# A change to a kernel

A Trainium2 kernel in raw Bass. Each change is traced through the code before it is run; then its result is given, and at the end why.

## The inputs

From the reference program:

~~~python
kernel_name = 'mk_prb_d1_jaxref_r4_d2ff12'
_drawn_inputs = setup_inputs
def setup_inputs(seed: int=0):
    np.random.seed(seed)
    _w = jnp.asarray
    def _L0_attn_setup():
        import jax, jax.numpy as jnp
        import numpy as np
        B, S, E, H = (2, 512, 256, 16)
        D = E // H
        NEG_INF = -1e+30
        def alibi_slopes(n_head):
            return jnp.asarray([2.0 ** (-8.0 * (i + 1) / n_head) for i in range(n_head)], dtype=jnp.float32)
        key = jax.random.key(seed)
        ks = jax.random.split(key, 5)
        scale = 0.02
        return {'x': jax.random.normal(ks[0], (B, S, E), dtype=jnp.float32), 'W_kqv': jax.random.normal(ks[1], (E, 3 * E), dtype=jnp.float32) * scale, 'b_kqv': jnp.zeros((3 * E,), dtype=jnp.float32), 'W_proj': jax.random.normal(ks[2], (E, E), dtype=jnp.float32) * scale, 'b_proj': jnp.zeros((E,), dtype=jnp.float32), 'slopes': alibi_slopes(H)}
    _L0_attn_in = _L0_attn_setup()
    def _L0_ffn_setup():
        import jax, jax.numpy as jnp
        import numpy as np
        key = jax.random.key(seed)
        k0, k1, k2, k3 = jax.random.split(key, 4)
        B, S, D, F, E = (8, 512, 256, 512, 8)
        x = jax.random.normal(k0, (B, S, D), dtype=jnp.float32)
        Wg = jax.random.normal(k1, (D, E), dtype=jnp.float32) * 0.02
        W1 = jax.random.normal(k2, (E, D, F), dtype=jnp.float32) * 0.02
        W2 = jax.random.normal(k3, (E, F, D), dtype=jnp.float32) * 0.02
        return {'x': x, 'Wg': Wg, 'W1': W1, 'W2': W2}
    _L0_ffn_in = _L0_ffn_setup()
    _d = {'L0_attn_x': _L0_attn_in['x'], 'L0_attn_W_kqv': _L0_attn_in['W_kqv'], 'L0_attn_b_kqv': _L0_attn_in['b_kqv'], 'L0_attn_W_proj': _L0_attn_in['W_proj'], 'L0_attn_b_proj': _L0_attn_in['b_proj'], 'L0_attn_slopes': _L0_attn_in['slopes'], 'L0_ffn_Wg': _L0_ffn_in['Wg'], 'L0_ffn_W1': _L0_ffn_in['W1'], 'L0_ffn_W2': _L0_ffn_in['W2']}
    _x0 = _d['L0_attn_x']
    _d['L0_attn_x'] = jax.random.normal(jax.random.fold_in(jax.random.key(seed), 1), (8, 512, 256), dtype=_x0.dtype)
    del _x0
    return _d
def setup_inputs(seed=0):
    import zlib
    import numpy as np
    out = dict(_drawn_inputs(seed))
    spreads = {'L0_attn_b_kqv': (0.0, 0.278), 'L0_attn_b_proj': (0.0, 0.1)}
    factors = {'L0_ffn_Wg': 4.0, 'L0_ffn_W1': 3.803, 'L0_ffn_W2': 3.721, 'L0_attn_slopes': 2.909}
    for name, (base, spread) in spreads.items():
        noise = np.random.default_rng([zlib.crc32(name.encode()), seed]).standard_normal(out[name].shape)
        drawn = base * np.exp(spread * noise) if base else spread * noise
        out[name] = jnp.asarray(drawn.astype(out[name].dtype))
    for name, factor in factors.items():
        out[name] = (out[name] * factor).astype(out[name].dtype)
    return out
~~~

## The kernel

This version passes the check below. Parts that the changes do not touch are left out, as marked.

~~~python
from contextlib import ExitStack
import concourse.bass as bass
from concourse import mybir
F32, F16, BF16 = mybir.dt.float32, mybir.dt.float16, mybir.dt.bfloat16
I32, U32 = mybir.dt.int32, mybir.dt.uint32
ALU = mybir.AluOpType
ACT = mybir.ActivationFunctionType
AX = mybir.AxisListType.X
P = 128
B, S, E, H, D = 8, 512, 256, 16, 16
T = B * S
NT = T // P
TB = S // P
EC = E // P
X, FF = 8, 512
FC = FF // P
CAP = T // X
SLOTS = 8
AHEAD = 6
TILES = NT + X
HG = 4
NG = H // HG
NP = H // 2
WS = 256.0
WQ = 16.0
SCORE = 1.0 / (4.0 * WQ * WQ)
POS = 32.0
SHIFT = 32768.0
NEG = -1e30 / SCORE
FAR_Q = -60000.0
EPS = 1e-5
HALF = 64
R_DATA = 3
BLOCKS = 3
ROWS = BLOCKS * D
R_SHIFT = R_DATA + ROWS
R_FREE = R_SHIFT + 2
QROWS = ROWS + 2
FARS = HALF - R_FREE
FAR = -(-S // (2 * FARS + 1))
MID = 256
VW = D + 1
ROW = 2 * E + 4
BITS = 30
ROUTED = 4
SCATTERS = ((5, 4), (6, 4))
YN = NG + 1
NO_TOKEN = 1 << 20
UNITS = [((0, 3),), ((1, 3),), ((0, 2), (0, 0)), ((1, 2), (1, 0)), ((0, 1), (1, 1))]
NU = len(UNITS)
PIECES = [(0, (0,)), (1, (0,)), (0, (1, 3)), (1, (1, 3)), (None, (2,))]
PARTS = [(c, j) for c in range(2) for j in range(len(PIECES))]
NSJ = len(PARTS)
SLOTS_ROW = NSJ * NG
LEAD = 10
STEPS = [(0, u) for u in (1, 8, 15, 22, 29, 36)] + [(n, u) for n in range(1, ROUTED) for u in (2, 8, 14)]
at_slot = lambda n, u: (n + u // SLOTS_ROW, u % SLOTS_ROW // NSJ, u % NSJ)
COUNT_AT = {at_slot(n, u): it for it, (n, u) in enumerate(STEPS)}
TOTAL_AT = {at_slot(n, u + 5): it for it, (n, u) in enumerate(STEPS)}
TAKE_AT = {at_slot(n, u + 6): it for it, (n, u) in enumerate(STEPS)}
assert 2 * len(STEPS) == BITS
UNITS_BY = lambda n, u: min((n * SLOTS_ROW + u + LEAD) // 2, NU * NG * (B - 1))
UNITS_AT = lambda n, u: range(UNITS_BY(n, u) if n + u else 0, UNITS_BY(n, u + 1))
TURN = SLOTS_ROW - LEAD + 1
PROJECT = {(2, 2): (0, (0, 1)), (2, 3): (0, (2, 3)), (2, 5): (1, (0, 1)), (2, 6): (1, (2, 3)),
           (2, 8): (2, (0, 1)), (2, 9): (2, (2, 3)), (3, 3): (3, (0, 1)), (3, 4): (3, (2, 3))}
RESIDUAL = {(2, 4): 0, (2, 7): 1, (3, 0): 2, (3, 5): 3}
W_AT = (0, 512, 1024, 896)
W_ALL = 1280
PIECES_AT = {3: (0,), 6: (1, 2, 3)}
NQ = 4
def layer(nc, x, w_kqv, b_kqv, w_proj, b_proj, slopes, wg, w1, w2, out):
    x_t = x.rearrange("b (t p) e -> b p t e", p=P)
    qk_d = [nc.dram_tensor(f"{n}_parts", [B, 2, r, NP * S], F16, kind="Internal").ap() for n, r in (("k", ROWS), ("q", QROWS))]
    xa_d = nc.dram_tensor("x_plus_attention", [T, E], F32, kind="Internal").ap()
    ws_d = nc.dram_tensor("expert_parts", [X, P, 2, 2, 1024], F16, kind="Internal").ap()
    xs_d = nc.dram_tensor("sorted_rows", [TILES * P, ROW // 2], I32, kind="Internal").ap()
    out_rows = out.rearrange("b s e -> (b s) e")
    xa_t = xa_d.rearrange("(b t p) e -> b p t e", p=P, t=TB)
    with ExitStack() as ctx:
        def sb(name, shape, dt):
            return ctx.enter_context(nc.sbuf_tensor(name, shape, dt))
        def sem(name):
            return ctx.enter_context(nc.semaphore(name))
        def sems(name, n=2):
            return [sem(f"{name}{i}") for i in range(n)]
        ps = ctx.enter_context(nc.psum_tensor("ps", [P, 8, 512], F32))
# ... lines 88 to 100 left out
        sno = sb("sno", [P, TILES, X], F32)
        iot = sb("iot", [P, TILES * X], I32)
        tok = sb("tok", [P, NT], I32)
        w_h = sb("w_h", [P, EC, 3 * E + X], F16)
        w_l = sb("w_l", [P, EC, 3 * E + X], F16)
        bqk = sb("bqk", [P, 4], F32)
        wp = sb("wp", [P, NG, E], F32)
        sl = sb("sl", [P, 7, H], F32)
        slb = sb("slb", [P, 3, H], F16)
        qs = sb("qs", [P, 2, 2, NP, S], F16)
        ks = sb("ks", [P, 2, NP, S], F16)
        pr_all = sb("pr_all", [P, 8, W_ALL], F32)
        vt = sb("vt", [P, B, TB, H, VW], F32)
        xnp = sb("xnp", [P, NT, ROW], F16)
        ysb = sb("ysb", [P, 2, S], F32)
        yt = sb("yt", [P, S // 32, 32], F32)
        rec = sb("rec", [P, S // 32], F32)
        rec_wide = sb("rec_wide", [P, S], F32)
        yn = sb("yn", [P, YN, S], F32)
        xr = sb("xr", [P, TB, E], F32)
        mx = sb("mx", [P, 2, 2, NP, TB], F32)
        cc = sb("cc", [HALF, 2, P], F16)
        w_low = sb("w_low", [P, 2, 512], F16)
        lg = sb("lg", [P, NT, X], F32)
        pe8 = sb("pe8", [P, NT, X], F32)
        pr = sb("pr", [P, X, NT], F32)
        thr8 = sb("thr8", [P, X], F32)
# ... lines 128 to 137 left out
        prt = rr[0][:, :, :].rearrange("p e t -> p (e t)")
        third = rr[1][:, :, :].bitcast(BF16)[:, :, 0:NT]
        prt_e = prt.rearrange("p (e t) -> p e t", e=X)
        pos = sb("pos", [P, NT], I32)
        ecmp = sb("ecmp", [P, TILES, X], F32)
        eidf = sb("eidf", [P, TILES], F32)
        place = sb("place", [P, SLOTS], F32)
        codes = sb("codes", [P, TILES // SLOTS], I32)
        bvs = w_low[:, :, :].rearrange("p a b -> p (a b)").bitcast(F32)[:, 0:NG * 32].rearrange("p (g c) -> p g c", g=NG)
        posi = rec_wide[:, :].bitcast(I32)
        c_rows = ysb[:, 0, :].bitcast(F16)[:, 0:S]
        K_POS, K_ONES = slice(0, 3), slice(32, 34)
        K_FAR, Q_FAR = slice(64, 64 + 2 * FARS), slice(96, 96 + 2 * FARS)
        wk_f = yn[:, :, :].rearrange("p a b -> p (a b)")[:, 0:EC * (3 * E + X)].rearrange("p (k c) -> p k c", k=EC)
        flat = pr_all[:, :, :].rearrange("p a b -> p (a b)")
        at = [0]
        def cut(n_bytes, dt, pattern=None, **dims):
            n = n_bytes // 4
            v = flat[:, at[0]:at[0] + n]
            at[0] += n
            assert at[0] <= 8 * W_ALL
            v = v if dt == F32 else v.bitcast(dt)
            return v.rearrange(pattern, **dims) if pattern else v
        xin = [cut(4096, F32, "p (t e) -> p t e", t=TB) for _ in range(3)]
        xn = cut(4096, F32, "p (t e) -> p t e", t=TB)
# ... lines 163 to 189 left out
        dve_step = sem("dve_step")
# ... lines 191 to 197 left out
        qk_made, hi_made, lo_made = sem("qk_made"), sem("hi_made"), sem("lo_made")
        parts_out = [sems(f"parts_out{p}_", 4) for p in range(2)]
        v_made, v_used = sem("v_made"), sem("v_used")
        we_in, we_hi, we_lo, we_out = sems("we_in"), sem("we_hi"), sem("we_lo"), sems("we_out")
        sl_made, al_made, rows_in = sem("sl_made"), sem("al_made"), sems("rows_in", 3)
        lg_made, exp8, pr_made = sem("lg_made"), sem("exp8"), sem("pr_made")
        grp_in = [sems(f"grp_in{p}_", NG) for p in range(2)]
        xr_in, xa_out = sem("xr_in"), sem("xa_out")
        sm_made, max_made = sem("sm_made"), sem("max_made")
        ct_made, c_made, c_in = sem("ct_made"), sem("c_made"), sems("c_in")
        s_made, exp_made, sel_made = sem("s_made"), sem("exp_made"), sem("sel_made")
        y_zero, y_made, y_copied, y_normal = sem("y_zero"), sem("y_made"), sem("y_copied"), sem("y_normal")
        pj_made, xadd_made = sem("pj_made"), sem("xadd_made")
        cnt_made, tot_made = sem("cnt_made"), sem("tot_made")
        rt_dve, rt_pe = sem("rt_dve"), sem("rt_pe")
        pos_made, scattered, list_init, w1_in, w2_in = sem("pos_made"), sem("scattered"), sem("list_init"), sem("w1_in"), sem("w2_in")
        xs_in, tt_made, xT_made, h_made, hg_made, hh_made, hl_made, o_made, ob_made = (
            sems("xs_in", SLOTS), sem("tt_made"), sem("xT_made"), sem("h_made"), sem("hg_made"), sem("hh_made"),
            sem("hl_made"), sem("o_made"), sem("ob_made"))
        xg_in, ob_out = sems("xg_in", SLOTS), sems("ob_out", SLOTS)
        rec_made = sem("rec_made")
        consts = sem("consts")
        apart = sem("apart")
        zrows_in, bvs_zero, bias_made, wp_made = sem("zrows_in"), sem("bvs_zero"), sem("bias_made"), sem("wp_made")
        zeros, marks_read, tot_read = sem("zeros"), sem("marks_read"), sem("tot_read")
        prt_made, thr_made = sem("prt_made"), sem("thr_made")
        block = ctx.enter_context(nc.Block())
        def after(eng, signal, value):
            if not isinstance(value, int) or value > 0:
                eng.wait_ge(signal, value)
        def wait_apart(eng, signal, value):
            eng.wait_ge(signal, value)
            eng.sem_inc(apart, 1)
        def halves(st, rows):
            return [st[HALF * e + rows.start:HALF * e + rows.stop] for e in range(2)]
        @block.sync
        def _(sp):
# ... lines 235 to 246 left out
            for j in range(HG):
                sp.dma_start(bvs[32 * j:32 * j + D, :, D], b_kqv[2 * E:3 * E].rearrange("(g j d) -> j d g", j=HG, d=D)[j],
                             allow_slow_non_contiguous=True).then_inc(cst_in, 16)
            sp.dma_start(wp[D:D + 1, 0, :], b_proj[None, :]).then_inc(cst_in, 16)
            def zero_rows():
                for p in range(2):
                    for e in range(2):
                        sp.dma_start(qs[HALF * e:HALF * (e + 1), p, 1 - e],
                                     empty[HALF * e:HALF * (e + 1), 0:S][:, None, :].broadcast_to([HALF, NP, S])
                                     ).then_inc(zeros, 16)
                sp.dma_start(qk_d[1][:, :, ROWS:QROWS, :].rearrange("b a r m -> (b a) (r m)"),
                             empty[0:2 * B, 0:S][:, None, :].broadcast_to([2 * B, 2 * NP, S])).then_inc(zrows_in, 16)
            def constant_rows():
                sp.wait_ge(consts, 1)
                sp.wait_ge(zeros, 64)
                def constants(dst, src):
                    n = dst.shape[0]
                    sp.dma_start(dst, c_rows[src][:, None, :].broadcast_to([n, dst.shape[1], S])).then_inc(rows_in[0], 16)
                for e in range(2):
                    r0 = HALF * e
# ... lines 267 to 272 left out
            def alibi_rows():
                sp.wait_ge(al_made, 2)
                for p in range(2):
                    sp.dma_start(qs[HALF:HALF + 3, p, 1], qs[0:3, 1, 0]).then_inc(rows_in[1], 16)
                sp.wait_ge(rows_in[1], 32)
                sp.dma_start(qs[0:3, 1, 0], qs[0:3, 0, 0]).then_inc(rows_in[2], 16)
            def load_group(n, g):
                p, cs = n % 2, slice(2 * g, 2 * g + 2)
                for e in range(2):
                    for dst, src in ((ks[HALF * e + R_DATA:HALF * e + R_SHIFT, p, cs], qk_d[0]),
                                     (qs[HALF * e + R_DATA:HALF * e + R_FREE, p, e, cs], qk_d[1])):
                        v = src[n, g // 2].rearrange("r (c e n) -> r e c n", e=2, n=S)
                        sp.dma_start(dst, v[:, e, 2 * (g % 2):2 * (g % 2) + 2, :]).then_inc(grp_in[p][g], 16)
            def store_parts(n, c):
                sp.wait_ge(lo_made, 4 * n + c + 1)
                both, again = ((0, 2), (1, 0))[c // 2]
                v = qk_d[c // 2][n, c % 2, :, :]
                sp.dma_start(v[both * D:(both + 2) * D].rearrange("(s d) (h n) -> (d h) s n", s=2, n=S),
                             pt[n % 2][c]).then_inc(parts_out[n % 2][c], 16)
                sp.dma_start(v[again * D:(again + 1) * D].rearrange("d (h n) -> (d h) n", n=S),
                             pt[n % 2][c][:, 0, :]).then_inc(parts_out[n % 2][c], 16)
            def load_x(n):
                sp.dma_start(xr[:, :, :], x_t[n]).then_inc(xr_in, 16)
# ... lines 296 to 315 left out
            def load_quarter(q):
                x_, a_, j = q // NQ, q % NQ // 2, q % 2
                after(sp, we_lo, q - 1)
                if a_ == 0:
                    sp.dma_start(wq[j], w1[x_, j * P:(j + 1) * P, :]).then_inc(we_in[j], 16)
                else:
                    sp.dma_start(wq[j].rearrange("p (k f) -> p k f", k=2),
                                 w2[x_, 2 * j * P:2 * (j + 1) * P, :]
                                 .rearrange("(k p) f -> p k f", p=P)).then_inc(we_in[j], 16)
            def store_quarter(q):
                x_, a_, j = q // NQ, q % NQ // 2, q % 2
                sp.wait_ge(we_lo, q + 1)
                for part in range(2):
                    sp.dma_start(ws_d[x_, :, part, a_, j * 512:(j + 1) * 512], wq_part[j][part]).then_inc(we_out[j], 16)
            def shift_rows(n):
                sp.wait_ge(c_made, n + 1)
                for e in range(2):
                    for r in range(2):
                        row = HALF * e + R_SHIFT + r
                        sp.dma_start(qs[row:row + 1, n % 2, e].rearrange("p c (t q) -> p (c t) q", q=P),
                                     cc[NP * TB * e:NP * TB * (e + 1), r, :]).then_inc(c_in[n % 2], 16)
            def store_sum(n):
                sp.wait_ge(xadd_made, TB * (n + 1))
                sp.dma_start(xa_t[n], xr[:, :, :]).then_inc(xa_out, 16)
            sp.wait_ge(v_made, NT)
            for q in range(2):
                load_quarter(q)
            for q in range(NQ):
                store_quarter(q)
                load_quarter(q + 2)
            shift_rows(0)
            for n in range(B):
                for g in range(NG):
                    q = NQ * (n + 1) + g
                    if NQ < q <= NQ * X:
                        store_quarter(q - 1)
                    if NQ * X > q + 1 and q > NQ:
                        load_quarter(q + 1)
                    if n == B - 1 and g == 0:
                        sp.wait_ge(scattered, 16 * NT)
                        for j in range(2):
                            sp.wait_ge(we_out[j], 32 * X * 2)
                        for a_ in range(2):
                            sp.dma_start(w1_sb[:, :, a_, :], ws_d[:, :, a_, 0, :].rearrange("x p w -> p x w")).then_inc(w1_in, 16)
                        sp.wait_ge(s_made, NSJ * NG * (B - 1))
                        sp.dma_start(w2_h, ws_d[:, :, 0, 1, :].rearrange("x p w -> p x w")).then_inc(w2_in, 16)
                        sp.dma_start(w2_l, ws_d[:, :, 1, 1, :].rearrange("x p w -> p x w")).then_inc(w2_in, 16)
                    if g == 3 and n < B - 1:
                        shift_rows(n + 1)
                    if g == 3 and n > 0:
                        store_sum(n - 1)
                        sp.wait_ge(xa_out, 16 * n)
                        load_x(n)
                    if n < B - 2:
                        sp.wait_ge(s_made, NSJ * (NG * n + g + 1))
                        load_group(n + 2, g)
            def load_tile(s, k, q):
                sp.dma_start(xs_sb[:, q, :].bitcast(I32), xs_d[bass.ds(s * P, P), :]).then_inc(xs_in[q], 16)
            sp.wait_ge(y_made, NG * B - 1)
            for q in range(SLOTS):
# ... lines 376 to 384 left out
        def _(pool):
            step = [0]
            def mark(ins):
                step[0] += 1
                ins.then_inc(pool_step, 1)
                pool.wait_ge(pool_step, step[0])
# ... lines 391 to 398 left out
            def halves_of_rows(n):
                pool.wait_ge(xn_made, n + 1)
                v = xnp[:, n * TB:(n + 1) * TB, :]
                mark(pool.tensor_copy(v[:, :, 0:E], xn))
                pool.tensor_tensor(v[:, :, E:2 * E], xn, v[:, :, 0:E], ALU.subtract).then_inc(xw_made, 1)
# ... lines 404 to 440 left out
            def ints(pattern, n, b0, out_ap, chan=0):
                mark(pool.iota(iot[:, 0:n], pattern=pattern, base=b0, channel_multiplier=chan))
                mark(pool.tensor_copy(out_ap, iot[:, 0:n]))
# ... lines 444 to 455 left out
            step[0] += SLOTS
            mark(pool.memset(empty[:, 2 * E:2 * E + 2].bitcast(I32), NO_TOKEN))
            pool.sem_inc(consts, 1)
            halves_of_rows(4)
            pool.wait_ge(sl_made, 1)
            for e in range(2):
                mark(pool.tensor_copy(qs[0:3, e, 0], sl[0:3, 6, :].rearrange("p (c e) -> p e c", e=2)[:, e][:, :, None]
                                      .broadcast_to([3, NP, S])))
            pool.sem_inc(al_made, 2)
            for n in range(5, B):
                halves_of_rows(n)
            def expert_low(q):
                j = q % 2
                pool.wait_ge(we_hi, q + 1)
                pool.tensor_tensor(wq_part[j][1], wq[j], wq_part[j][0], ALU.subtract).then_inc(we_lo, 1)
            def normalise(G):
                pool.wait_ge(rec_made, G + 1)
                if G >= YN:
                    pool.wait_ge(pj_made, TB * ((G - YN) // NG + 1))
                pool.tensor_tensor(yn[:, G % YN, :], ysb[:, G % 2, :], rec_wide[:, :], ALU.mult).then_inc(y_normal, 1)
            def scatter(t):
                pool.indirect_dma_start(out=xs_d, out_offset=bass.IndirectOffsetOnAxis(ap=pos[:, t:t + 1].bitcast(U32), axis=0),
                                        in_=xnp[:, t, :].bitcast(I32), in_offset=None).then_inc(scattered, 16)
            pool.wait_ge(bias_made, 1)
            for q in range(NQ):
                expert_low(q)
            pool.dma_start(xs_d.rearrange("(s p) c -> p s c", p=P),
                           empty[:, :].bitcast(I32)[:, None, :].broadcast_to([P, TILES, ROW // 2])).then_inc(list_init, 16)
            sent = 0
            for n in range(B):
# ... lines 486 to 488 left out
                for g in range(NG):
                    G = NG * n + g
                    for c in range(2):
                        pool.wait_ge(exp_made, NSJ * G + (c + 1) * len(PIECES))
                        h0 = HG * (g % 2) + 2 * c
                        for h in (h0, h0 + 1):
                            c0 = h * W_ALL if h < 7 else h * W_ALL + P - S
                            v = flat[:, c0:c0 + 3 * S].rearrange("p (t q) -> p t q", q=S)
                            v = v[:, :, 0:P] if h < 7 else v[:, :, S - P:S]
# ... lines 498 to 513 left out
            def tile_c(s, k, q):
                token = xs_sb[:, q, 2 * E:2 * E + 2].bitcast(U32)
                wait_apart(pool, xs_in[q], 16 * (k + 1))
                pool.indirect_dma_start(out=xg[:, q, :], out_offset=None, in_=xa_d,
                                        in_offset=bass.IndirectOffsetOnAxis(ap=token, axis=0),
                                        bounds_check=T - 1, oob_is_err=False).then_inc(xg_in[q], 16)
            def scatter_c(s, k, q):
                token = xs_sb[:, q, 2 * E:2 * E + 2].bitcast(U32)
                wait_apart(pool, ob_made, s + 1)
                pool.indirect_dma_start(out=out_rows, out_offset=bass.IndirectOffsetOnAxis(ap=token, axis=0),
                                        in_=ob[:, q, :], in_offset=None,
                                        bounds_check=T - 1, oob_is_err=False).then_inc(ob_out[q], 16)
# ... lines 526 to 541 left out
        def _(act):
            def root(n):
                act.wait_ge(stats, n + 1)
                act.activation(std[:, :], mv[:, :, 1], ACT.Sqrt, bias=epst[:, 0:1]).then_inc(std_made, 1)
            def take_rows(n):
                act.wait_ge(t_made, n + 1)
                after(act, v_made, 4 * (n - 1))
                for a_ in range(2):
                    act.activation(xt[n % 2][:, a_].rearrange("p k n -> p (k n)"), bank[a_].bitcast(F16),
                                   ACT.Copy).then_inc(t_used, 1)
# ... lines 552 to 567 left out
            for n in range(B):
                def hi(c):
                    act.wait_ge(qk_made, 4 * n + c + 1)
                    after(act, parts_out[n % 2][c], 32 * (n // 2))
                    act.activation(pt[n % 2][c][:, 0, :], bank[2 + c], ACT.Identity, bias=bqk[:, c:c + 1]).then_inc(hi_made, 1)
# ... lines 573 to 575 left out
                for c in range(4):
                    hi(c)
                    if n < B - 1 and c == 2:
                        take_rows(n + 1)
                if n < B - 2:
# ... lines 581 to 588 left out
            def expert_high(q):
                j = q % 2
                act.wait_ge(we_in[j], 16 * (q // 2 + 1))
                after(act, we_out[j], 32 * (q // 2))
                act.activation(wq_part[j][0], wq[j], ACT.Copy, scale=WS)
                act.activation(wq[j], wq[j], ACT.Copy, scale=WS).then_inc(we_hi, 1)
            def copy_y(G):
                act.wait_ge(y_made, G + 1)
                after(act, y_normal, G - 1)
                act.activation(ysb[:, G % 2, :], bank[6], ACT.Copy).then_inc(y_copied, 1)
            for q in range(NQ):
                expert_high(q)
            for n in range(B):
                for g in range(NG):
                    G = NG * n + g
                    after(act, y_made, G - 1)
                    for k, (c, j) in enumerate(PARTS):
                        v = NSJ * G + k
                        h0, (e, ts) = HG * (g % 2) + 2 * c, PIECES[j]
                        src, c0 = bank[4 + v % 2], W_AT[ts[0]]
                        if e is None:
                            src, dst = src.rearrange("p (e n) -> p e n", e=2), pr_all[:, h0:h0 + 2, c0:c0 + S // 2]
                        else:
                            dst = pr_all[:, h0 + e, c0:c0 + S]
                        act.wait_ge(s_made, v + 1)
                        act.activation(dst, src, ACT.Exp, scale=SCORE).then_inc(exp_made, 1)
                        if k == 8 and G >= 1:
                            copy_y(G - 1)
                        if k == 5 and n < X - 1:
                            expert_high(NQ * (n + 1) + g)
            copy_y(NG * B - 1)
            def gelu(s, q):
                act.wait_ge(h_made, s + 1)
                after(act, hl_made, s - 1)
                act.activation(hg[:, q, :], bank[2 + q], ACT.Gelu, scale=1.0 / WS).then_inc(hg_made, 1)
                act.wait_ge(hg_made, s + 1)
                after(act, o_made, s - 1)
                act.activation(hh[:, q, 0, :], hg[:, q, :], ACT.Copy).then_inc(hh_made, 1)
            gelu(0, 0)
# ... lines 628 to 632 left out
        def _(dve):
            step = [0]
            def mark(ins):
                step[0] += 1
                ins.then_inc(dve_step, 1)
                dve.wait_ge(dve_step, step[0])
            def measure(n):
                dve.wait_ge(x_in[n % 3], 16 * (n // 3 + 1))
                for t in range(TB):
                    last = dve.bn_stats(bst[:, t, :], xin[n % 3][:, t, :])
                mark(last)
                after(dve, std_made, n)
                for t in range(TB):
                    last = dve.bn_aggr(mv[:, t, :], bst[:, t, :])
                last.then_inc(stats, 1)
            def normal_rows(n):
                dve.wait_ge(std_made, n + 1)
                mark(dve.reciprocal(rstd[:, :], std[:, :]))
                after(dve, xw_made, n)
                for t in range(TB):
                    last = dve.tensor_scalar(xn[:, t, :], xin[n % 3][:, t, :], mv[:, t, 0:1], rstd[:, t:t + 1],
                                             ALU.subtract, ALU.mult)
                last.then_inc(xn_made, 1)
                dve.wait_ge(xn_made, n + 1)
                dve.sem_inc(x_free, 1)
# ... lines 658 to 704 left out
            def row_max(n1, g, k):
                u = NU * (NG * n1 + g) + k
                dve.wait_ge(sm_made, u + 1)
                c0 = 0
                if k == NU - 1:
                    last = dve.tensor_reduce(mx[:, n1 % 2, :, 2 * g:2 * g + 2, 1],
                                             ps[:, 2 * (u % 2):2 * (u % 2) + 2, :].rearrange("p e (c n) -> p e c n", c=2),
                                             AX, ALU.max)
                for c, t in UNITS[k][:0 if k == NU - 1 else None]:
                    w = P * (t + 1)
                    last = dve.tensor_reduce(mx[:, n1 % 2, :, 2 * g + c, t], ps[:, 2 * (u % 2):2 * (u % 2) + 2, c0:c0 + w],
                                             AX, ALU.max)
                    c0 += w
                last.then_inc(max_made, 1)
            def make_shift(n1):
                dve.wait_ge(ct_made, n1 + 1)
                if n1 >= 1:
                    dve.wait_ge(c_in[(n1 - 1) % 2], 64 * ((n1 - 1) // 2 + 1))
                v = bank[7][0:HALF, 256:256 + P]
                mark(dve.tensor_scalar(cc[:, 0, :], v, -1.0 / SHIFT, None, ALU.mult))
                dve.scalar_tensor_tensor(out=cc[:, 1, :], in0=v, scalar=-1.0 / SHIFT, in1=cc[:, 0, :],
                                         op0=ALU.mult, op1=ALU.subtract).then_inc(c_made, 1)
            def invert(G):
                dve.wait_ge(y_copied, G + 1)
                mark(dve.transpose(yt[:, :, :].rearrange("p b c -> p (b c)"), ysb[:, G % 2, :]))
                mark(dve.reciprocal(rec[:, :], yt[:, :, D]))
                after(dve, y_normal, G)
                dve.transpose(rec_wide[:, :], rec[:, :, None].broadcast_to([P, S // 32, 32])
                              ).then_inc(rec_made, 1)
            def residual(n, t, src):
                dve.wait_ge(xr_in, 16 * (n + 1))
                dve.wait_ge(pj_made, TB * n + t + 1)
                dve.tensor_tensor(xr[:, t, :], src, xr[:, t, :], ALU.add).then_inc(xadd_made, 1)
            for g in range(NG):
                for k in range(NU):
                    row_max(0, g, k)
            make_shift(0)
            dve.wait_ge(exp8, 1)
            mark(dve.tensor_reduce(r32[:, 1, :], pe8[:, :, :], AX, ALU.add))
            mark(dve.reciprocal(r32[:, 2, :], r32[:, 1, :]))
            mark(dve.tensor_tensor(pr[:, :, :].rearrange("p e t -> p t e"), pe8[:, :, :], bc(r32[:, 2, :]), ALU.mult))
            dve.sem_inc(pr_made, 1)
            def turn_back():
                dve.wait_ge(prt_made, 1)
                mark(dve.tensor_copy(prt, bank[7][:, 0:256]))
            def bisect_count(it):
                mark(dve.tensor_tensor(cand[:, :].bitcast(U32), thr[:, :].bitcast(U32).broadcast_to([P, 3]), bits[:, it, :],
                                       ALU.bitwise_or))
                with nc.allow_low_precision("counts up to 256 are exact"):
                    for j, marks in enumerate((hit, gtb, third)):
                        last = dve.tensor_scalar(marks[:, :, :], prt_e, cand[:, j:j + 1], None,
                                                 ALU.is_ge, ALU.add, accum_out=cnt1[:, j:j + 1])
                last.then_inc(cnt_made, 1)
            def bisect_take(it):
                dve.wait_ge(tot_made, it + 1)
                mark(dve.tensor_scalar(acc[:, :], bank[7][:, 384:387], float(CAP), None, ALU.is_ge))
                dve.sem_inc(tot_read, 1)
                for j in range(3):
                    mark(dve.copy_predicated(thr[:, :], acc[:, j:j + 1], cand[:, j:j + 1]))
                if it == BITS // 2 - 1:
                    dve.sem_inc(thr_made, 1)
# ... lines 766 to 768 left out
            TT = lambda *a, **k: mark(dve.tensor_tensor(*a, **k))
            def offsets(dst, k):
                dve.wait_ge(rt_pe, k)
                mark(dve.tensor_copy(rr[2][:, :, :], bank[7][:, 256:512].rearrange("p (e t) -> p e t", e=X)))
                fl = lambda a_: a_[:, :, :].rearrange("p e t -> p (e t)")
                mark(dve.tensor_tensor_scan(fl(dst), fl(seg), fl(rr[2]), 0.0, ALU.mult, ALU.add))
                mark(dve.tensor_copy(r8[:, 2, :], dst[:, :, NT - 1]))
                TT(dst[:, :, :], dst[:, :, :], rr[2][:, :, :], ALU.subtract)
                TT(dst[:, :, :], bank[7][:, 0:256].rearrange("p (e t) -> p e t", e=X), dst[:, :, :], ALU.add)
                dve.sem_inc(marks_read, 1)
            def mark_ties():
                dve.wait_ge(prt_made, 2)
                mark(dve.tensor_copy(thr8[:, :], bank[7][:, 0:P].rearrange("p (e a) -> p e a", e=X)[:, :, 0]))
                TT(gtb[:, :, :], pr[:, :, :], e8(thr8), ALU.is_gt)
                with nc.allow_low_precision("counts up to 32 are exact"):
                    mark(dve.tensor_reduce(cnt[:, :], gtb[:, :, :], AX, ALU.add))
                dve.sem_inc(cnt_made, 1)
                TT(hit[:, :, :], pr[:, :, :], e8(thr8), ALU.is_equal)
            def places_left():
                dve.wait_ge(tot_made, BITS // 2 + 1)
                mark(dve.tensor_scalar(r8[:, 0, :], bank[7][:, 384:384 + X], -1.0, float(CAP), ALU.mult, ALU.add))
                dve.sem_inc(rt_dve, 1)
            def pick():
                offsets(rr[0], 1)
                TT(rr[0][:, :, :], rr[0][:, :, :], e8(r8[:, 0, :]), ALU.is_lt)
                TT(rr[0][:, :, :], rr[0][:, :, :], hit[:, :, :], ALU.mult)
                TT(rr[0][:, :, :], rr[0][:, :, :], gtb[:, :, :], ALU.max)
            def rank():
                mark(dve.tensor_reduce(r32[:, 0, :], by_t(rr[0]), AX, ALU.max))
                TT(rr[0][:, :, :], rr[0][:, :, :], t32(r32[:, 0, :]), ALU.is_ge)
                TT(rr[1][:, :, :], rr[0][:, :, :], pr[:, :, :], ALU.mult)
                mark(dve.scalar_tensor_tensor(out=rr[1][:, :, :], in0=rr[0][:, :, :], scalar=-1.0, in1=rr[1][:, :, :],
                                              op0=ALU.add, op1=ALU.add))
                mark(dve.tensor_reduce(r32[:, 1, :], by_t(rr[1]), AX, ALU.max))
                TT(rr[1][:, :, :], rr[1][:, :, :], t32(r32[:, 1, :]), ALU.is_equal)
            def choose():
                TT(rr[1][:, :, :], rr[1][:, :, :], rank8[:, :, :], ALU.mult)
                mark(dve.tensor_reduce(r32[:, 2, :], by_t(rr[1]), AX, ALU.max))
                TT(hit[:, :, :], rr[1][:, :, :], t32(r32[:, 2, :]), ALU.is_equal)
                dve.sem_inc(rt_dve, 1)
            def weigh():
                TT(rr[1][:, :, :], hit[:, :, :], pr[:, :, :], ALU.mult)
                mark(dve.tensor_reduce(r32[:, 3, :], by_t(rr[1]), AX, ALU.max))
                mark(dve.tensor_scalar(r32[:, 3, :], r32[:, 3, :], 1.0 / WS, None, ALU.mult))
                offsets(rr[0], 2)
            def lay_tiles():
                TT(rr[1][:, :, :], e8(r8[:, 2, :]), lim[:, :, :], ALU.is_gt)
                mark(dve.tensor_reduce(r8[:, 3, :], rr[1][:, :, :], AX, ALU.add))
                mark(dve.memset(r8[:, 0, :], 1.0))
                mark(dve.tensor_tensor_scan(r8[:, 4, :], r8[:, 0, :], r8[:, 3, :], 0.0, ALU.mult, ALU.add))
                TT(r8[:, 5, :], r8[:, 4, :], r8[:, 3, :], ALU.subtract)
                mark(dve.tensor_scalar(r8[:, 5, :], r8[:, 5, :], float(P), None, ALU.mult))
            def place_tokens():
                TT(rr[0][:, :, :], rr[0][:, :, :], e8(r8[:, 5, :]), ALU.add)
                TT(rr[0][:, :, :], rr[0][:, :, :], hit[:, :, :], ALU.mult)
                mark(dve.tensor_reduce(r32[:, 4, :], by_t(rr[0]), AX, ALU.add))
                mark(dve.tensor_copy(pos[:, :], r32[:, 4, :]))
                mark(dve.tensor_copy(xnp[:, :, 2 * E:2 * E + 2].bitcast(I32).rearrange("p t a -> p (t a)"), tok[:, :]))
                mark(dve.tensor_copy(xnp[:, :, 2 * E + 2:].bitcast(F32).rearrange("p t a -> p (t a)"), r32[:, 3, :]))
                dve.sem_inc(pos_made, 1)
            def list_experts():
                dve.wait_ge(list_init, 16)
                TT(ecmp[:, :, :], r8[:, 4, :][:, None, :].broadcast_to([P, TILES, X]), sno[:, :, :], ALU.is_le)
                mark(dve.tensor_reduce(eidf[:, :], ecmp[:, :, :], AX, ALU.add))
                mark(dve.tensor_scalar(eidf[:, :], eidf[:, :], float(X - 1), None, ALU.min))
                groups = lambda ap: ap.rearrange("p (a s) -> p a s", s=SLOTS)
                TT(groups(eidf[:, :]), groups(eidf[:, :]), place[:, None, :].broadcast_to([P, TILES // SLOTS, SLOTS]),
                   ALU.mult)
                mark(dve.tensor_reduce(r8[:, 0, 0:TILES // SLOTS], groups(eidf[:, :]), AX, ALU.add))
                mark(dve.tensor_copy(codes[:, :], r8[:, 0, 0:TILES // SLOTS]))
                dve.sem_inc(pos_made, 1)
            routing = {(0, 2): mark_ties, (0, 6): places_left, (1, 0): pick, (1, 2): rank, (1, 6): choose, (2, 1): weigh,
                       (2, 8): lay_tiles, (3, 3): place_tokens, (3, 7): list_experts}
            for n in range(B):
                for g in range(NG):
                    for k in range(NSJ):
                        u = NSJ * g + k
                        for m in UNITS_AT(n, u):
                            row_max(1 + m // (NU * NG), m // NU % NG, m % NU)
                        if n < B - 1 and u == TURN + 1:
                            make_shift(n + 1)
                        if k == 2 and NG * n + g >= 2:
                            invert(NG * n + g - 2)
                        if n > 0 and (g, k) in RESIDUAL:
                            residual(n - 1, RESIDUAL[g, k], bank[7][:, 0:E])
                        if (n, g, k) == (0, 0, 1):
                            turn_back()
                        if (n, g, k) in TAKE_AT:
                            bisect_take(TAKE_AT[n, g, k])
                        if (n, g, k) in COUNT_AT:
                            bisect_count(COUNT_AT[n, g, k])
                        if n == ROUTED and (g, k) in routing:
                            routing[g, k]()
            def take_x(s, q):
                dve.wait_ge(tt_made, s + 1)
                dve.tensor_copy(xT[:, q].rearrange("p a n -> p (a n)"), bank[q].bitcast(F16)[:, 0:512]).then_inc(xT_made, 1)
            def low(s, q):
                dve.wait_ge(hh_made, s + 1)
                dve.tensor_tensor(hh[:, q, 1, :], hg[:, q, :], hh[:, q, 0, :], ALU.subtract).then_inc(hl_made, 1)
            def combine(s, k, q):
                dve.wait_ge(o_made, s + 1)
                dve.wait_ge(xg_in[q], k * 16 + 16)
                after(dve, ob_out[q], k * 16)
                dve.scalar_tensor_tensor(out=ob[:, q, :], in0=bank[4 + q % 2][:, 0:E],
                                         scalar=xs_sb[:, q, 2 * E + 2:].bitcast(F32), in1=xg[:, q, :],
                                         op0=ALU.mult, op1=ALU.add).then_inc(ob_made, 1)
            def steps(s, k, tiles, more=SLOTS):
                for q in range(tiles):
                    combine(s + q, k, q)
                    if q < more + 1:
                        low(s + q + 1, (q + 1) % 2)
                    if q < more - 1 or more == SLOTS:
                        take_x(s + q + 3, (q + 1) % 2)
# ... lines 882 to 897 left out
        def _(pe):
            pe.wait_ge(const_made, 4)
            def six(out, lhs, rhs):
                terms = [(0, 0), (0, 1), (1, 0)]
                for k in range(EC):
                    for j, (a_, b_) in enumerate(terms):
                        last = pe.matmul(out, lhs(a_, k), rhs(b_, k), start=(k == 0 and j == 0),
                                         stop=(k == EC - 1 and j == 2))
                return last
            def turn_rows(n):
                pe.wait_ge(xw_made, n + 1)
                after(pe, t_used, 2 * n)
                for t in range(TB):
                    for a_ in range(2):
                        for k in range(EC):
                            last = pe.transpose(bank[a_].bitcast(F16)[:, k * S + t * P:k * S + (t + 1) * P],
                                                xnp[:, n * TB + t, (a_ * EC + k) * P:(a_ * EC + k + 1) * P], id16[:, :])
                last.then_inc(t_made, 1)
            turn_rows(0)
            pe.wait_ge(w_split, 4)
            W = (w_h, w_l)
# ... lines 919 to 932 left out
            pe.wait_ge(v_used, NT)
            pe.wait_ge(cst_in, 16 * (2 * HG + 1))
            for g in range(NG):
                last = pe.matmul(bank[7][0:32, 0:E], bvs[:, g, :], wp[:, g, :], start=(g == 0), stop=(g == NG - 1))
# ... lines 937 to 973 left out
            def with_v(G, blocks):
                n, g = G // NG, G % NG
                for t in blocks:
                    if t == 0:
                        pe.wait_ge(sel_made, 6 * (G + 1))
                        after(pe, y_copied, G)
                    for h in range(HG):
                        last = pe.matmul(bank[6][32 * h:32 * h + VW, t * P:S], vt[:, n, t, g * HG + h, :],
                                         pr_all[:, HG * (g % 2) + h, W_AT[t]:W_AT[t] + S - t * P], start=(t == 0),
                                         stop=(t == TB - 1), skip_group_check=True)
                if t == TB - 1:
                    last.then_inc(y_made, 1)
            def turn_max(n1):
                pe.wait_ge(max_made, NU * NG * (n1 + 1))
                pe.transpose(bank[7][0:HALF, 256:256 + P], mx[:, n1 % 2].rearrange("p e c t -> p (e c t)"),
                             idf[:, :]).then_inc(ct_made, 1)
            def project(n, t, groups, dst, begin=True):
                pe.wait_ge(y_normal, NG * n + groups[-1] + 1)
                for g in groups:
                    last = pe.matmul(dst, yn[:, (NG * n + g) % YN, t * P:(t + 1) * P], wp[:, g, :], start=(begin and g == 0),
                                     stop=(g == NG - 1), skip_group_check=True)
                if groups[-1] == NG - 1:
                    last.then_inc(pj_made, 1)
            def total(it):
                pe.wait_ge(cnt_made, it + 1)
                pe.matmul(bank[7][:, 384:387], own[:, :], cnt1[:, :], start=True, stop=True).then_inc(tot_made, 1)
            def over_limit():
                pe.wait_ge(cnt_made, BITS // 2 + 1)
                pe.matmul(bank[7][:, 384:384 + X], ones[:, :], cnt[:, :], start=True, stop=True).then_inc(tot_made, 1)
            def turn_chances():
                pe.wait_ge(pr_made, 1)
                v = pr[:, :, :].rearrange("p e t -> p (e t)").rearrange("p (m b) -> p m b", b=2)
                for b in range(2):
                    last = pe.transpose(bank[7][:, b * P:(b + 1) * P], v[:, :, b], idf[:, :])
                last.then_inc(prt_made, 1)
            def turn_limits():
                pe.wait_ge(thr_made, 1)
                pe.transpose(bank[7][:, 0:P], thr[:, 0:1].broadcast_to([P, P]), idf[:, :]).then_inc(prt_made, 1)
            pe.wait_ge(rows_in[0], 16 * 8)
            pe.wait_ge(zeros, 64)
# ... lines 1014 to 1022 left out
            def count_marks(k):
                pe.wait_ge(rt_dve, k)
                v = hit[:, :, :].rearrange("p e t -> p (e t)")
                pe.matmul(bank[7][:, 0:256], tri[:, :], v, start=True, stop=True)
                last = pe.matmul(bank[7][:, 256:512], ones[:, :], v, start=True, stop=True)
                last.then_inc(rt_pe, 1)
            for n in range(B):
                for g in range(NG):
                    G = NG * n + g
# ... lines 1032 to 1065 left out
            def turn_x(s, k, q):
                pe.wait_ge(xs_in[q], k * 16 + 16)
                for j in range(4):
                    last = pe.transpose(bank[q % 2].bitcast(F16)[:, j * P:(j + 1) * P], xs_sb[:, q, j * P:(j + 1) * P], id16[:, :])
                last.then_inc(tt_made, 1)
            def experts_of(k, count=SLOTS):
                code = pe.value_load(codes[0:1, bass.ds(k, 1)], min_val=0, max_val=X ** SLOTS - 1)
                return [pe.snap((code // X ** j) % X, min_val=0, max_val=X - 1) for j in range(count)]
# ... lines 1074 to 1086 left out
            def down(s, q, e):
                pe.wait_ge(hl_made, s + 1)
                after(pe, ob_made, s - 1)
                w2p = (w2_h, w2_l)
                for f in range(FC):
                    for j, (a_, b_) in enumerate([(0, 0), (0, 1), (1, 0)]):
                        last = pe.matmul(bank[4 + q][:, 0:E], hh[:, q, a_, f * P:(f + 1) * P],
                                         w2p[b_][:, bass.ds(e, 1), f * E:(f + 1) * E].rearrange("p x w -> p (x w)"),
                                         start=(f == 0 and j == 0), stop=(f == FC - 1 and j == 2))
                last.then_inc(o_made, 1)
# ... lines 1097 to 1110 left out
            pe.wait_ge(w2_in, 32)
            pe.wait_ge(y_copied, NG * B)
            def steps(s, k, more=SLOTS):
                experts = experts_of(k) + (experts_of(k + 1, 2) if more == SLOTS else [])
                for q in range(SLOTS):
                    down(s + q, q % 2, experts[q])
                    if q < more:
                        up(s + q + 2, q % 2, experts[q + 2])
                    if q < more - 1 or more == SLOTS:
                        turn_x(s + q + 3, k + (q + 3) // SLOTS, (q + 3) % SLOTS)
# ... lines 1121 to 1124 left out
_INS = ['L0_attn_x', 'L0_attn_W_kqv', 'L0_attn_b_kqv', 'L0_attn_W_proj', 'L0_attn_b_proj', 'L0_attn_slopes',
        'L0_ffn_Wg', 'L0_ffn_W1', 'L0_ffn_W2']
def kernel(**inputs):
# ... lines 1128 to 1133 left out
    for name in _INS:
        a = _np.ascontiguousarray(inputs[name])
        arrays[f"in_{name}_dram"] = a
        args.append(nc.dram_tensor(f"in_{name}_dram", a.shape, _mybir.dt.from_np(a.dtype), kind="ExternalInput").ap())
    args.append(nc.dram_tensor("out_0_dram", (B, S, E), _mybir.dt.float32, kind="ExternalOutput").ap())
# ... lines 1139 to 1142 left out
~~~

## The check

Each version is built for the chip and then run in the instruction-level simulator with its race detector on. The run must end, and the outputs must be finite and agree with the reference within bounds. A version can fail by a data race, a semaphore race, a deadlock, NaN or inf, wrong values, a read of memory that it has not written, or a refusal by the build. The simulator fills memory that was never written with NaN and refuses most reads of bytes that still belong to an earlier tile. The race detector takes semaphore waits and drains, with what follows from them, as order. Queue order serves between TensorE's matmuls and transposes, except in the row-tile case below; on another engine it does not order a compute instruction's write after an earlier compute instruction's read, whatever the distance. It also counts as data races, when nothing orders them, two engines on one PSUM bank and 32-partition quadrant, reads included; two matmuls from different row tiles of one tiling mode into one bank and quadrant; and two Pool instructions in which different Q7 cores both read or both write the same 16 partitions, the cores being counted from each operand's start partition. A wait on an engine's compute instruction covers its earlier compute instructions. Most reads of SBUF or PSUM bytes last written under another tensor's name are refused, padding included.

## Change 1, to the kernel above

~~~diff
--- before.py
+++ after.py
@@ -45,6 +45,7 @@
 ROUTED = 4
 SCATTERS = ((5, 4), (6, 4))
 YN = NG + 1
+SPREAD = NG * (B - 1)
 NO_TOKEN = 1 << 20
 UNITS = [((0, 3),), ((1, 3),), ((0, 2), (0, 0)), ((1, 2), (1, 0)), ((0, 1), (1, 1))]
 NU = len(UNITS)
@@ -73,6 +74,7 @@
     x_t = x.rearrange("b (t p) e -> b p t e", p=P)
     qk_d = [nc.dram_tensor(f"{n}_parts", [B, 2, r, NP * S], F16, kind="Internal").ap() for n, r in (("k", ROWS), ("q", QROWS))]
     xa_d = nc.dram_tensor("x_plus_attention", [T, E], F32, kind="Internal").ap()
+    sum_d, inv_d = [nc.dram_tensor(n, [2, HG, S], F32, kind="Internal").ap() for n in ("sums", "inverses")]
     ws_d = nc.dram_tensor("expert_parts", [X, P, 2, 2, 1024], F16, kind="Internal").ap()
     xs_d = nc.dram_tensor("sorted_rows", [TILES * P, ROW // 2], I32, kind="Internal").ap()
     out_rows = out.rearrange("b s e -> (b s) e")
@@ -113,9 +115,10 @@
         vt = sb("vt", [P, B, TB, H, VW], F32)
         xnp = sb("xnp", [P, NT, ROW], F16)
         ysb = sb("ysb", [P, 2, S], F32)
-        yt = sb("yt", [P, S // 32, 32], F32)
         rec = sb("rec", [P, S // 32], F32)
-        rec_wide = sb("rec_wide", [P, S], F32)
+        sums = sb("sums_spread", [P, S // 32], F32)
+        rec_wide = sb("rec_wide", [P, 2, S], F32)
+        yt = ks[:, 0, 0:2].rearrange("p c n -> p (c n)").bitcast(F32).rearrange("p (a b) -> p a b", b=32)
         yn = sb("yn", [P, YN, S], F32)
         xr = sb("xr", [P, TB, E], F32)
         mx = sb("mx", [P, 2, 2, NP, TB], F32)
@@ -144,7 +147,7 @@
         place = sb("place", [P, SLOTS], F32)
         codes = sb("codes", [P, TILES // SLOTS], I32)
         bvs = w_low[:, :, :].rearrange("p a b -> p (a b)").bitcast(F32)[:, 0:NG * 32].rearrange("p (g c) -> p g c", g=NG)
-        posi = rec_wide[:, :].bitcast(I32)
+        posi = rec_wide[:, 0, :].bitcast(I32)
         c_rows = ysb[:, 0, :].bitcast(F16)[:, 0:S]
         K_POS, K_ONES = slice(0, 3), slice(32, 34)
         K_FAR, Q_FAR = slice(64, 64 + 2 * FARS), slice(96, 96 + 2 * FARS)
@@ -216,6 +219,7 @@
             sem("hl_made"), sem("o_made"), sem("ob_made"))
         xg_in, ob_out = sems("xg_in", SLOTS), sems("ob_out", SLOTS)
         rec_made = sem("rec_made")
+        sum_out, sum_in, inv_made, inv_out, rec_in = sems("sum_out"), sem("sum_in"), sem("inv_made"), sem("inv_out"), sems("rec_in")
         consts = sem("consts")
         apart = sem("apart")
         zrows_in, bvs_zero, bias_made, wp_made = sem("zrows_in"), sem("bvs_zero"), sem("bias_made"), sem("wp_made")
@@ -337,6 +341,19 @@
             def store_sum(n):
                 sp.wait_ge(xadd_made, TB * (n + 1))
                 sp.dma_start(xa_t[n], xr[:, :, :]).then_inc(xa_out, 16)
+            def spread_sums(G):
+                sp.wait_ge(sum_out[G % 2], 16 * (G // 2 + 1))
+                after(sp, inv_made, G)
+                sp.dma_start(sums[:, :], sum_d[G % 2].rearrange("j (c w) -> (j c) w", w=S // 32)).then_inc(sum_in, 16)
+            def spread_inverses(G):
+                sp.wait_ge(inv_made, G + 1)
+                after(sp, rec_in[G % 2], 64 * (G // 2))
+                sp.dma_start(inv_d[G % 2].rearrange("j (c w) -> (j c) w", w=S // 32), rec[:, :]).then_inc(inv_out, 16)
+                sp.wait_ge(inv_out, 16 * (G + 1))
+                after(sp, y_normal, G - 1)
+                for j in range(HG):
+                    sp.dma_start(rec_wide[32 * j:32 * j + 32, G % 2, :], inv_d[G % 2, j].partition_broadcast(32)
+                                 ).then_inc(rec_in[G % 2], 16)
             sp.wait_ge(v_made, NT)
             for q in range(2):
                 load_quarter(q)
@@ -347,10 +364,17 @@
             for n in range(B):
                 for g in range(NG):
                     q = NQ * (n + 1) + g
+                    spread = 0 <= NG * n + g - 2 < SPREAD
+                    if spread:
+                        spread_sums(NG * n + g - 2)
                     if NQ < q <= NQ * X:
                         store_quarter(q - 1)
                     if NQ * X > q + 1 and q > NQ:
                         load_quarter(q + 1)
+                    if g == 3 and n < B - 1:
+                        shift_rows(n + 1)
+                    if spread:
+                        spread_inverses(NG * n + g - 2)
                     if n == B - 1 and g == 0:
                         sp.wait_ge(scattered, 16 * NT)
                         for j in range(2):
@@ -360,8 +384,6 @@
                         sp.wait_ge(s_made, NSJ * NG * (B - 1))
                         sp.dma_start(w2_h, ws_d[:, :, 0, 1, :].rearrange("x p w -> p x w")).then_inc(w2_in, 16)
                         sp.dma_start(w2_l, ws_d[:, :, 1, 1, :].rearrange("x p w -> p x w")).then_inc(w2_in, 16)
-                    if g == 3 and n < B - 1:
-                        shift_rows(n + 1)
                     if g == 3 and n > 0:
                         store_sum(n - 1)
                         sp.wait_ge(xa_out, 16 * n)
@@ -469,10 +491,13 @@
                 pool.wait_ge(we_hi, q + 1)
                 pool.tensor_tensor(wq_part[j][1], wq[j], wq_part[j][0], ALU.subtract).then_inc(we_lo, 1)
             def normalise(G):
-                pool.wait_ge(rec_made, G + 1)
+                if G < SPREAD:
+                    pool.wait_ge(rec_in[G % 2], 64 * (G // 2 + 1))
+                else:
+                    pool.wait_ge(rec_made, G - SPREAD + 1)
                 if G >= YN:
                     pool.wait_ge(pj_made, TB * ((G - YN) // NG + 1))
-                pool.tensor_tensor(yn[:, G % YN, :], ysb[:, G % 2, :], rec_wide[:, :], ALU.mult).then_inc(y_normal, 1)
+                pool.tensor_tensor(yn[:, G % YN, :], ysb[:, G % 2, :], rec_wide[:, G % 2, :], ALU.mult).then_inc(y_normal, 1)
             def scatter(t):
                 pool.indirect_dma_start(out=xs_d, out_offset=bass.IndirectOffsetOnAxis(ap=pos[:, t:t + 1].bitcast(U32), axis=0),
                                         in_=xnp[:, t, :].bitcast(I32), in_offset=None).then_inc(scattered, 16)
@@ -596,6 +621,10 @@
                 act.wait_ge(y_made, G + 1)
                 after(act, y_normal, G - 1)
                 act.activation(ysb[:, G % 2, :], bank[6], ACT.Copy).then_inc(y_copied, 1)
+            def send_sums(G):
+                act.wait_ge(y_copied, G + 1)
+                after(act, sum_in, 16 * (G - 1))
+                act.dma_start(sum_d[G % 2], ysb[D:P:32, G % 2, :]).then_inc(sum_out[G % 2], 16)
             for q in range(NQ):
                 expert_high(q)
             for n in range(B):
@@ -614,6 +643,8 @@
                         act.activation(dst, src, ACT.Exp, scale=SCORE).then_inc(exp_made, 1)
                         if k == 8 and G >= 1:
                             copy_y(G - 1)
+                        if k == 9 and 1 <= G <= SPREAD:
+                            send_sums(G - 1)
                         if k == 5 and n < X - 1:
                             expert_high(NQ * (n + 1) + g)
             copy_y(NG * B - 1)
@@ -729,8 +760,12 @@
                 mark(dve.transpose(yt[:, :, :].rearrange("p b c -> p (b c)"), ysb[:, G % 2, :]))
                 mark(dve.reciprocal(rec[:, :], yt[:, :, D]))
                 after(dve, y_normal, G)
-                dve.transpose(rec_wide[:, :], rec[:, :, None].broadcast_to([P, S // 32, 32])
+                dve.transpose(rec_wide[:, G % 2, :], rec[:, :, None].broadcast_to([P, S // 32, 32])
                               ).then_inc(rec_made, 1)
+            def invert_spread(G):
+                dve.wait_ge(sum_in, 16 * (G + 1))
+                after(dve, inv_out, 16 * G)
+                dve.reciprocal(rec[:, :], sums[:, :]).then_inc(inv_made, 1)
             def residual(n, t, src):
                 dve.wait_ge(xr_in, 16 * (n + 1))
                 dve.wait_ge(pj_made, TB * n + t + 1)
@@ -847,7 +882,9 @@
                             row_max(1 + m // (NU * NG), m // NU % NG, m % NU)
                         if n < B - 1 and u == TURN + 1:
                             make_shift(n + 1)
-                        if k == 2 and NG * n + g >= 2:
+                        if k == 6 and 0 <= NG * n + g - 2 < SPREAD:
+                            invert_spread(NG * n + g - 2)
+                        if k == 2 and NG * n + g - 2 >= SPREAD:
                             invert(NG * n + g - 2)
                         if n > 0 and (g, k) in RESIDUAL:
                             residual(n - 1, RESIDUAL[g, k], bank[7][:, 0:E])
~~~

### Trace

1. Hunks in order.
   - `SPREAD = NG * (B - 1)` = 28.
   - `sum_d`, `inv_d`: DRAM, [2, 4, 512] F32.
   - `yt` becomes a view of `ks[:, 0, 0:2]`; `sums` is new, [128, 16] F32; `rec_wide` gains two slots; `posi` views slot 0.
   - New semaphores `sum_out` (2), `sum_in`, `inv_made`, `inv_out`, `rec_in` (2).
   - SP gains `spread_sums` and `spread_inverses`, called at iteration G+2 for G in 0..27; `shift_rows` moves up before them.
   - Pool: `normalise` waits `rec_in` for G < 28 and `rec_made` from 28 on.
   - ACT: `send_sums(G-1)` at k == 9.
   - DVE: `invert_spread` at k == 6 for G < 28; `invert` at k == 2 only from G = 28. Both write `rec`.

2. Shapes and values. `ysb[D:P:32, G % 2, :]` is partitions 16, 48, 80, 112, four rows of 512, matching `sum_d[G % 2]`. In "j (c w) -> (j c) w" with w = 16, c = 32 and j stride 512 = 32·16, so 128 partitions of 16. `rec` returns by the same layout, so `inv_d[p, j, n]` is 1/sum of head j, column n. Four broadcasts of 32 partitions fill `rec_wide[:, p, :]`. The old path gave each quadrant the same row of inverses. The values agree. The DMA partition step of 32 lies in dim 0, where the Trainium skill has the DGE take the partition from.

3. Space. `yt` as its own tensor gave up 16·32·4 = 2048 B; `rec_wide` takes 2048 B more, `sums` 64 B. Growth is 64 B, which likely fits.

4. Is `sum_d` protected? `send_sums(G)` waits `y_copied` ≥ G+1, then `after(act, sum_in, 16 * (G - 1))`. For G = 0 and 1 nothing is waited and the two slots are fresh; for G = 2 it waits 16, so the read of slot 0 by `spread_sums(0)` is complete. For G = 27 it waits 416, the 26th read, G = 25, same slot. `sum_out[p]` therefore has one DMA in flight, and its wait `16 * (G // 2 + 1)` is met by the right one.

5. Is `sums` protected? `after(sp, inv_made, G)` means that reciprocal G-1 is done before DMA G overwrites it. Reciprocal G waits `sum_in` 16·(G+1). One DMA is in flight on `sum_in`, so no partial counts mix.

6. `inv_d` and `rec_wide`. `spread_inverses(G)` waits `rec_in[G % 2]` ≥ 64·(G//2) before it stores slot G%2, so the broadcasts of G-2 have finished reading. It waits `inv_out` 16·(G+1) before reading back. `after(sp, y_normal, G - 1)` means `normalise(G-2)` has read that `rec_wide` slot. `normalise(G)` waits 64·(G//2+1), all four broadcasts. For `invert(28)`, `after(dve, y_normal, G)` covers `normalise(26)`, the last reader of slot 0.

7. `ysb` reuse. `copy_y(G)` waits `y_normal` ≥ G-1, so `normalise(G-2)` is done; that had waited `rec_in`, which follows `inv_out`, `inv_made`, `sum_in` and `sum_out` of G-2. The DMA read of `ysb` is ordered before the overwrite.

8. `yt` over `ks[:, 0, 0:2]`: does anything still read parity 0? `invert` first runs for G = 28, in batch 7, whose parity is 1. Its `y_copied` ≥ 29 follows `y_made` 29 on PE, after the batch 6 scores. `load_group` stops at `n < B - 2`, so the last load goes to parity 1. The name is still `ks`, and the transpose writes all 512 words before `yt[:, :, D]` is read. Whether a left-out view also takes these bytes late is not shown.

9. Deadlock on SP? At iteration G it waits `sum_out` of G-2, sent by ACT at iteration G-1, k = 9. With g = 3, `shift_rows(n+1)` waits `c_made`, which DVE gives at u = 32, that is (3, 2), and DVE's k = 6 comes later. SP then waits `inv_made` from k = 6, and only after that `store_sum`, whose residual is at (3, 5). The printed order has no cycle. Pool's placement of `expert_low` against `normalise` is left out.

10. `rec` now has an outside reader, the DMA `sp.dma_start(inv_d[G % 2]..., rec[:, :])`. Who holds the next write back? In `invert_spread(G)`: `after(dve, inv_out, 16 * G)`, which covers the store of G-1. At G = 1 it waits 16, at G = 27 it waits 432. Among the spread trips this is right.

11. The last trip into the other path: is the write of `rec` by `invert(28)` held behind the store of G = 27? That store completes at `inv_out` = 448. `invert(28)` does `dve.wait_ge(y_copied, 29)`, a marked transpose, then `mark(dve.reciprocal(rec[:, :], yt[:, :, D]))`. The wait `after(dve, y_normal, G)`, 28, comes only after that reciprocal. Nothing in `invert` waits on `inv_out`.

12. Could the order arrive through `y_copied` ≥ 29? `copy_y(28)` runs on ACT at iteration 29, k = 8, and waits `y_made` 29 and `y_normal` ≥ 27. The 27th normalise is G = 26, which follows `rec_in` of 26 and so `inv_out` 432 only. The store of 27 leads to `normalise(27)`, `y_normal` 28, one too many.

13. Other ways into DVE between `invert_spread(27)` (iteration 29, k = 6) and `invert(28)` (iteration 30, k = 2). With n = 7, `UNITS_BY` is capped at NU·NG·7 = 140, so no `row_max` remains; `make_shift` needs n < 7; routing is at n = 4; the residuals of n = 7 begin at (2, 4), after (2, 2). No wait comes between. Through PE: `y_made` 29 needs `sel_made` 6·29 and the scores. The projections that wait `y_normal` 28 are those with groups (2, 3), first at (2, 3), iteration 30, later than the expected place of `with_v(28)`, though its call is left out. Through Pool: `normalise(27)` needs sums sent at ACT's iteration 28, k = 9, and an inverse from DVE's iteration 29, so it should fall after the selections of G = 28 that `y_made` 29 needs; that call line is also left out.

14. The marks of `invert(28)` cover only DVE's own instructions, not an SP DMA. The DMA read of `rec` for G = 27 and the reciprocal's write of `rec` for G = 28 are thus unordered by the printed waits. In time the store is probably early, so values may come out right, but for these two the detector takes only waits as order.

15. Weighing. Values, space and the steady-state handshakes hold. The handover from 27 to 28 lacks an `inv_out` wait before `rec` is rewritten, and this follows from the waits on any schedule unless an unseen Pool or PE order supplies it. The overlay of `yt` and Pool's order are lesser, unseen risks. The forecast is a data race on `rec` between SP's inverse store and DVE's reciprocal.

Verdict before the run: it fails with a data race (chance of passing: 14 in 100).

### Result

The version failed with a data race.

~~~text
RaceCondition: Single-core race (core 0)
WRITE(rec) without proper synchronization with prior op READ(rec) that updates inv_out to 448, but this WRITE only waited on inv_out >= 432. The prior op is SDMA packets on HWDGE queue of SP (qSPDynamicHW) engines 0,1,2,3,4,5,6,7,8,9,10,11,12,13,14,15 (#533 on engine 0).
Prior Instruction I-923 :  SP DMACopy wait:S[rec_in1]>=832 out=[dt.float32@inverses_set+2048:[[16, 128], [1, 16]]] in=[dt.float32@rec_set:[[16, 128], [1, 16]]] queue=qSPDynamicHW mode=Copy oob_is_err=True cce_op=AluOpType.bypass single_packet=False ant_dge_precooked=True  update:S[inv_out]+=16
Current Instruction I-4379 : DVE Reciprocal wait:S[dve_step]>=164 out=[dt.float32@rec_set:[[16, 128], [1, 16]]] in=[dt.float32@ks_set+16:[[4096, 128], [32, 16]]]  update:S[dve_step]++1
~~~

## Trying a fix

Step 11 of the trace found this fault. The message's READ is SP's store of `rec` for G = 27, which updates `inv_out` to 448; the WRITE is the reciprocal in `invert(28)`, covered only to 432. A repair can make DVE wait for 448 before that write.

~~~diff
--- before.py
+++ after.py
@@ -759,4 +759,5 @@
                 dve.wait_ge(y_copied, G + 1)
                 mark(dve.transpose(yt[:, :, :].rearrange("p b c -> p (b c)"), ysb[:, G % 2, :]))
+                dve.wait_ge(inv_out, 16 * SPREAD)
                 mark(dve.reciprocal(rec[:, :], yt[:, :, D]))
                 after(dve, y_normal, G)
~~~

The 28 stores bring `inv_out` to exactly 448, so the new wait closes the race and can be met. SP issues store 27 at iteration 29 after DVE's k = 6 there, before `invert(28)` at iteration 30, so no printed cycle arises. Later `invert` calls find the count already reached, and no space changes. The remaining risk is a second fault hidden behind this one, in the late use of `yt` over `ks` or in the left-out order of Pool and PE. Chance of passing: 87 in 100.

The patched version passed the check.

The run confirms that the wait for 448 orders SP's last read of `rec` before the reciprocal of `invert(28)`, and that the check finds no second fault behind it; the patched version was not run on a chip. The patch cures the fault. It gives up no part of the change: the transpose into `yt` stays ahead of the wait, and from `invert(29)` on the count is already reached.

## Why change 1 failed

The deciding rule is in the Trainium skill's pages on the architecture and on DMA: engines synchronise only through semaphores, and a DMA's data movement is known complete only at its full semaphore count. In the printed lines of the kernel before the change no DMA touched `rec`; only DVE wrote and read it, with marks between. A chip has the same missing order, so the inverses of G = 27 could be overwritten before they are read; whether the timing would ever allow it was not run.

The trace in hindsight. The forecast was right. Steps 10 to 12 decided it. One detail of step 1 is false: `shift_rows` moves up before `spread_inverses` only and stands after `spread_sums`, which is the order that step 9 uses; the verdict does not rest on it. Step 13 rested on left-out call sites of `with_v`, `project` and `normalise`; the message settles that none of them supplies the order. The pass of the patched version shows that the `yt` overlay on `ks` (step 8), the SP order (step 9) and the steady-state handshakes (steps 4 to 7) raise no objection in the simulator. Step 8's doubt about a left-out late view of those bytes is settled that far only.

To carry over. When a buffer gains a DMA reader in one phase of a loop and another routine takes over writing it in the next phase, check that the first write after the handover waits for the last DMA's full semaphore count, here 448 and not 432, or for a signal that can only come after that count is reached.
